# A change to a kernel

A Trainium2 kernel in Tile for eight cores. Each change is traced through the code before it is run; then its result is given, and at the end why.

## The inputs

From the reference program:

~~~python
kernel_name = 'mk_sandwich_d1_jaxref_r8_27681c'
~~~

The reference program's inputs, by name, type and shape, before any split over the cores:

~~~text
L0_attn_x: bfloat16 [16, 256, 256]
L0_attn_wq_codes: bfloat16 [256, 2048]
L0_attn_wq_scales: bfloat16 [8, 2048]
L0_attn_bq: bfloat16 [2048]
L0_attn_wk_codes: bfloat16 [256, 2048]
L0_attn_wk_scales: bfloat16 [8, 2048]
L0_attn_bk: bfloat16 [2048]
L0_attn_wv_codes: bfloat16 [256, 2048]
L0_attn_wv_scales: bfloat16 [8, 2048]
L0_attn_bv: bfloat16 [2048]
L0_attn_wo_codes: bfloat16 [2048, 256]
L0_attn_wo_scales: bfloat16 [64, 256]
L0_attn_bo: bfloat16 [256]
L0_ffn_gate_weight: bfloat16 [64, 256]
L0_ffn_Wg: bfloat16 [64, 176, 256]
L0_ffn_Wu: bfloat16 [64, 176, 256]
L0_ffn_Wd: bfloat16 [64, 256, 176]
L0_ffn_Sg: bfloat16 [352, 256]
L0_ffn_Su: bfloat16 [352, 256]
L0_ffn_Sd: bfloat16 [256, 352]
~~~

## The kernel

This version passes the check below. Parts that the changes do not touch are left out, as marked.

~~~python
import math
import concourse.bass as bass
from concourse import mybir
from concourse.masks import make_identity
FP = mybir.dt.float32
BF = mybir.dt.bfloat16
U32 = mybir.dt.uint32
I32 = mybir.dt.int32
I16 = mybir.dt.int16
ALU = mybir.AluOpType
ACT = mybir.ActivationFunctionType
AX = mybir.AxisListType
PSUM = bass.MemoryType.PSUM
DRAM = bass.MemoryType.DRAM
RG = [list(range(8))]
NH = 16
EPS = 1e-5
def input_shard_spec():
    a = ("core_a", "core_b", "hbm")
    return {
        "L0_ffn_Wg": (a, None, None),
        "L0_ffn_Wu": (a, None, None),
        "L0_ffn_Wd": (a, None, None),
    }
def kernel(tc, ins, outs):
    nc = tc.nc
    out = outs[0]
    pid = nc.partition_id()
    V, S, G, T = nc.vector, nc.scalar, nc.gpsimd, nc.tensor
    dma = nc.sync.dma_start
    x = ins["L0_attn_x"]
    SCALE = 1.0 / math.sqrt(128.0)
    with (
        tc.sbuf_pool(name="per", bufs=1) as per,
        tc.tile_pool(name="wk", bufs=2) as wk,
        tc.tile_pool(name="dr", bufs=1, space=DRAM) as dr,
    ):
        pa_cm = tc.tile_pool(name="pa", bufs=1)
        pa = pa_cm.__enter__()
        ps_cm = tc.tile_pool(name="ps", bufs=2, space=PSUM)
        ps = ps_cm.__enter__()
        def psg(shape, dt=FP, name="g"):
            return ps.tile(shape, dt, tag="g", bufs=3, name=name)
        def pss(shape, dt=FP, name="s"):
            return ps.tile(shape, dt, tag="s", bufs=2, name=name)
        xt = per.tile([128, 4, 256], BF, name="xt")
        for i2 in range(2):
            dma(
                out=xt[:, 2 * i2 : 2 * i2 + 2, :],
                in_=x[bass.ds(pid + 8 * i2, 1)].rearrange("b (t p) d -> p (b t) d", p=128),
            )
        wqkv = {n: [] for n in "qkv"}
        braw = per.tile([48, 128], BF, name="braw")
        for hg in range(4):
            cs = slice(hg * 512, hg * 512 + 512)
            for n in "qkv":
                w = pa.tile([128, 2, 512], BF, name=f"w{n}{hg}")
                sc = pa.tile([128, 512], BF, tag="sc", bufs=12, name="sc")
                q = nc.scalar.dma_start if hg == 0 and n != "v" else dma
                q(out=w[:], in_=ins[f"L0_attn_w{n}_codes"].rearrange("(p k) f -> p k f", k=2)[:, :, cs])
                sv = ins[f"L0_attn_w{n}_scales"][:, cs]
                (nc.scalar.dma_start if hg == 0 and n == "q" else dma)(out=sc[:], in_=sv.unsqueeze(1).to_broadcast([8, 16, 512]))
                (G if n == "v" and hg > 0 else V).tensor_tensor(w[:], w[:], sc[:].unsqueeze(1).to_broadcast([128, 2, 512]), ALU.mult)
                wqkv[n].append(w)
            if hg == 0:
                for i, n in enumerate("qkv"):
                    dma(out=braw[16 * i : 16 * i + 16], in_=ins[f"L0_attn_b{n}"].rearrange("(h d) -> h d", d=128))
        wo = per.tile([128, 16, 256], BF, name="wo")
        dma(out=wo[:], in_=ins["L0_attn_wo_codes"].rearrange("(k p) f -> p k f", p=128))
        sv = ins["L0_attn_wo_scales"].rearrange("(k b) f -> b k f", b=4)
        wosc = pa.tile([128, 16, 256], BF, name="wosc")
        for b in range(4):
            dma(out=wosc[32 * b : 32 * b + 32], in_=sv[b : b + 1].to_broadcast([32, 16, 256]))
        bo = per.tile([1, 256], BF, name="bo")
        dma(out=bo[:], in_=ins["L0_attn_bo"].rearrange("(o f) -> o f", o=1))
        gwr = per.tile([64, 256], BF, name="gwr")
        dma(out=gwr[:], in_=ins["L0_ffn_gate_weight"][:, :])
        sgr = per.tile([88, 4, 256], BF, name="sgr")
        sur = per.tile([88, 4, 256], BF, name="sur")
        sdr = per.tile([128, 2, 352], BF, name="sdr")
        dma(out=sgr[:], in_=ins["L0_ffn_Sg"].rearrange("(k p) f -> p k f", p=88))
        dma(out=sur[:], in_=ins["L0_ffn_Su"].rearrange("(k p) f -> p k f", p=88))
        dma(out=sdr[:], in_=ins["L0_ffn_Sd"].rearrange("(k p) f -> p k f", p=128))
        wgr = per.tile([88, 16, 256], BF, name="wgr")
        wur = per.tile([88, 16, 256], BF, name="wur")
        wdr = per.tile([128, 16, 176], BF, name="wdr")
        dma(out=wgr[:], in_=ins["L0_ffn_Wg"].rearrange("e (k p) f -> p (e k) f", p=88))
        dma(out=wur[:], in_=ins["L0_ffn_Wu"].rearrange("e (k p) f -> p (e k) f", p=88))
        dma(out=wdr[:], in_=ins["L0_ffn_Wd"].rearrange("e (k p) f -> p (e k) f", p=128))
        mhalf = per.tile([128, 4], FP, name="mhalf")
        G.memset(mhalf[:], -0.5)
        def rstd_of(mv, n, name):
            r = wk.tile([128, n], FP, tag="rstd", name=name)
            G.tensor_scalar(r[:], mv[:, :, 1], EPS, None, ALU.add)
            G.tensor_tensor(r[:], r[:], mhalf[:, 0:n], ALU.pow)
            return r
        def stats(mv, i, src):
            st = wk.tile([128, 6], FP, tag="bst", bufs=4, name="bst")
            V.bn_stats(st[:], src)
            V.bn_aggr(mv[:, i, :], st[:])
        ident = per.tile([128, 128], BF, name="ident")
        make_identity(nc, ident[:])
        xn = per.tile([128, 4, 256], BF, name="xn")
        xT = per.tile([128, 2, 512], BF, name="xT")
        for b in range(2):
            mv0 = wk.tile([128, 2, 2], FP, tag="mv", name="mv0")
            for tt in range(2):
                stats(mv0, tt, xt[:, 2 * b + tt, :])
            r0 = rstd_of(mv0, 2, "r0")
            pt = psg([128, 2, 256], BF, name="xTp")
            for tt in range(2):
                t = 2 * b + tt
                V.tensor_scalar(xn[:, t, :], xt[:, t, :], mv0[:, tt, 0:1], r0[:, tt : tt + 1], ALU.subtract, ALU.mult)
                for k in range(2):
                    T.transpose(pt[:, k, tt * 128 : tt * 128 + 128], xn[:, t, :].rearrange("p (c k) -> p k c", k=2)[:, k, :], ident[:])
            S.copy(xT[:, :, b * 256 : b * 256 + 256], pt[:])
        bqk = per.tile([128, 48], FP, name="bqk")
        pt = psg([128, 48], BF, name="bTp")
        T.transpose(pt[:], braw[:], ident[0:48, 0:48])
        V.tensor_copy(bqk[:], pt[:])
        bvT = per.tile([128, 16], BF, name="bvT")
        V.tensor_copy(bvT[:], bqk[:, 32:48])
        identf = per.tile([128, 128], FP, name="identf")
        make_identity(nc, identf[:])
        ones = per.tile([128, 128], BF, name="ones")
        G.memset(ones[:], 1.0)
        tri = per.tile([128, 128], BF, name="tri")
        G.affine_select(out=tri[:], in_=ones[:], pattern=[[1, 128]], compare_op=ALU.is_ge, fill=0.0, base=0, channel_multiplier=-1)
        onesE = per.tile([128, 63], BF, name="onesE")
        G.memset(onesE[:], 0.0)
        G.memset(onesE[:, 31:32], 1.0)
        pcol_i = per.tile([128, 1], I32, name="pcol_i")
        G.iota(pcol_i[:], pattern=[[0, 1]], base=0, channel_multiplier=1)
        pcol = per.tile([128, 1], FP, name="pcol")
        G.tensor_copy(pcol[:], pcol_i[:])
        def fiota(name, shape, pattern, base=0, dt=FP, rr=None, **kw):
            t = per.tile(shape, dt, name=name)
            G.iota(t[:] if rr is None else t[:].rearrange(rr, **kw), pattern=pattern, base=base, channel_multiplier=0, allow_small_or_imprecise_dtypes=True)
            return t
        colE = fiota("colE", [128, 128], [[0, 16], [1, 8]], rr="p (q e) -> p q e", e=8)
        colJ = fiota("colJ", [128, 128], [[1, 16], [0, 8]], rr="p (q e) -> p q e", e=8)
        row_i = per.tile([128, 2], I32, name="row_i")
        V.tensor_scalar(row_i[:, 0:1], pcol_i[:], 7, None, ALU.bitwise_and)
        V.tensor_scalar(row_i[:, 1:2], pcol_i[:], 3, None, ALU.logical_shift_right)
        row = per.tile([128, 2], FP, name="row")
        G.tensor_copy(row[:], row_i[:])
        selE = per.tile([128, 128], BF, name="selE")
        V.tensor_scalar(selE[:], colE[:], row[:, 0:1], None, ALU.is_equal)
        sel = per.tile([128, 128], BF, name="sel")
        V.scalar_tensor_tensor(sel[:], colJ[:], row[:, 1:2], selE[:], ALU.is_gt, ALU.mult)
        HM = per.tile([96, 12, 8], BF, name="HM")
        colH = fiota("colH", [96, 96], [[1, 12], [0, 8]], rr="p (q e) -> p q e", e=8)
        V.tensor_scalar(HM[:].rearrange("p a b -> p (a b)"), colH[:], row[0:96, 1:2], None, ALU.is_equal)
        selX = per.tile([96, 8, 8], BF, name="selX")
        V.tensor_copy(selX[:], selE[0:96, 0:8].unsqueeze(1).to_broadcast([96, 8, 8]))
        hi_pos = per.tile([96, 1], FP, name="hi_pos")
        V.tensor_scalar(hi_pos[:], row[0:96, 1:2], 0.5, None, ALU.is_gt)
        V.tensor_scalar(selX[:, 0, :], selX[:, 0, :], hi_pos[:], None, ALU.mult)
        row0 = per.tile([96, 1], FP, name="row0")
        V.tensor_scalar(row0[:], pcol[0:96], 0.5, None, ALU.is_lt)
        ioH = fiota("ioH", [128, 96], [[1, 12], [0, 8]], dt=I16, rr="p (q e) -> p q e", e=8)
        ioL = fiota("ioL", [128, 64], [[1, 8], [0, 8]], dt=I16, rr="p (q e) -> p q e", e=8)
        jq = [fiota(f"jq{hb}", [128, 16, 64], [[128, 16], [0, 64]], base=128 + 2048 * hb, dt=BF) for hb in range(2)]
        gtab = fiota("gtab", [32, 8, 4], [[2, 8], [16, 2], [1, 2]], rr="p r (a b) -> p r a b", b=2)
        gown = per.tile([32, 4], FP, name="gown")
        V.tensor_copy(gown[:].rearrange("p (o f) -> p o f", o=1), gtab[:, bass.ds(pid, 1), :])
        cf = per.tile([32, 4], BF, name="cf")
        V.tensor_scalar(cf[:], gown[:], pcol[0:32], None, ALU.is_gt)
        coef = per.tile([32, 4, 128], BF, name="coef")
        G.tensor_copy(coef[:], cf[:].unsqueeze(2).to_broadcast([32, 4, 128]))
        allx = dr.tile([4224, 320], BF, name="allx")
        yd = dr.tile([4224, 256], BF, name="yd")
        zz = per.tile([128, 320], BF, name="zz")
        G.memset(zz[:], 0.0)
        dma(out=allx[0:128, :], in_=zz[:])
        dma(out=yd[:].rearrange("(a p) f -> p a f", p=128), in_=zz[:, 0:256].unsqueeze(1).to_broadcast([128, 33, 256]))
        A2 = per.tile([8, 96], FP, name="A2")
        G.memset(A2[:], 0.0)
        oT = per.tile([128, NH, 512], BF, name="oT")
        qk_t = {}
        v_t = {}
        on_t = {}
        vvs = [pa.tile([128, 2, 4, 132], BF, name=f"vv{i}") for i in range(3)]
        for vv in vvs:
            V.memset(vv[:, :, :, 128:129], 1.0)
        def qk_head(b, hg, j):
            if j == 0:
                qk_t[b, hg] = pa.tile([128, 2, 4, 256], BF, tag="qk", bufs=3, name="qk")
            h = hg * 4 + j
            p = psg([128, 2, 256])
            for i, n in enumerate("qk"):
                for k in range(2):
                    T.matmul(p[:, i, :], wqkv[n][hg][:, k, j * 128 : j * 128 + 128], xT[:, k, b * 256 : b * 256 + 256], start=(k == 0), stop=(k == 1))
            for i in range(2):
                if i == 1 and j % 2 == 1:
                    V.tensor_scalar(qk_t[b, hg][:, i, j, :], p[:, i, :], bqk[:, 16 * i + h : 16 * i + h + 1], None, ALU.add)
                else:
                    S.activation(qk_t[b, hg][:, i, j, :], p[:, i, :], ACT.Identity, bias=bqk[:, 16 * i + h : 16 * i + h + 1])
        def v_tile(b, hg, tt):
            if tt == 0:
                v_t[b, hg] = vvs[(b * 4 + hg) % 3]
            t = 2 * b + tt
            p = psg([128, 512])
            for k in range(2):
                T.matmul(p[:], xT[:, k, t * 128 : t * 128 + 128], wqkv["v"][hg][:, k, :], start=(k == 0), stop=(k == 1))
            V.tensor_copy(v_t[b, hg][:, tt, :, 0:128], p[:].rearrange("p (h d) -> p h d", d=128))
        def qkv(b, hg):
            return [lambda j=j: qk_head(b, hg, j) for j in range(4)] + [lambda tt=tt: v_tile(b, hg, tt) for tt in range(2)]
        def scores(b, hg, jp):
            pT = pa.tile([128, 2, 2, 256], BF, tag="pT", bufs=3, name="pT")
            qk = qk_t[b, hg]
            for jj in range(2):
                sp = pss([128, 2, 256], name="sp")
                for kt in range(2):
                    T.matmul(sp[:, kt, :], qk[:, 1, jp * 2 + jj, kt * 128 : kt * 128 + 128], qk[:, 0, jp * 2 + jj, :], start=True, stop=True)
                S.activation(pT[:, jj], sp[:], ACT.Exp, scale=SCALE)
            return pT
        def av(b, hg, jp, pT, qt):
            vt = v_t[b, hg]
            if jp == 0 and qt == 0:
                on_t[b, hg] = wk.tile([128, 2, 4, 128], BF, tag="on", bufs=2, name="on")
            on = on_t[b, hg]
            op = ps.tile([128, 2, 129], FP, tag="o", bufs=2, name="op")
            for jj in range(2):
                for kt in range(2):
                    T.matmul(op[:, jj, :], pT[:, jj, kt, qt * 128 : qt * 128 + 128], vt[:, kt, jp * 2 + jj, 0:129], start=(kt == 0), stop=(kt == 1))
            rec = wk.tile([128, 2, 1], FP, tag="rec", bufs=4, name="rec")
            V.reciprocal(rec[:], op[:, :, 128:129])
            V.tensor_tensor(on[:, qt, jp * 2 : jp * 2 + 2, :], op[:, :, 0:128], rec[:].to_broadcast([128, 2, 128]), ALU.mult)
        def otr(b, hg):
            on = on_t[b, hg]
            for qt in range(2):
                tp = psg([128, 4, 128], BF, name="oTp")
                for j in range(4):
                    T.transpose(tp[:, j, :], on[:, qt, j, :], ident[:])
                c0 = b * 256 + qt * 128
                (S.copy if qt == 0 else V.tensor_copy)(oT[:, hg * 4 : hg * 4 + 4, c0 : c0 + 128], tp[:])
        bo2 = per.tile([1, 2, 2, 256], BF, name="bo2")
        def out_bias():
            pb_ = psg([1, 256], name="bvo")
            for h in range(NH):
                T.matmul(pb_[:], bvT[:, h : h + 1], wo[:, h, :], start=(h == 0), stop=(h == NH - 1))
            bf = wk.tile([1, 2, 256], FP, tag="bf", bufs=1, name="bf")
            V.tensor_tensor(bf[:, 0, :], pb_[:], bo[:], ALU.add)
            V.tensor_copy(bo2[:, 0, 0, :], bf[:, 0, :])
            V.tensor_tensor(bf[:, 1, :], bf[:, 0, :], bo2[:, 0, 0, :], ALU.subtract)
            V.tensor_copy(bo2[:, 1, 0, :], bf[:, 1, :])
            V.tensor_copy(bo2[:, :, 1, :], bo2[:, :, 0, :])
        ap_t = {}
        def oproj(b, h0, h1):
            if h0 == 0:
                ap_t[b] = ps.tile([128, 2, 256], FP, tag="ap", bufs=1, name="ap")
                for i in range(2):
                    T.matmul(ap_t[b][:].rearrange("p a f -> p (a f)"), ones[0:1, :], bo2[:, i].rearrange("p a f -> p (a f)"), start=(i == 0), stop=False)
            for h in range(h0, h1):
                for tt in range(2):
                    t = 2 * b + tt
                    T.matmul(ap_t[b][:, tt, :], oT[:, h, t * 128 : t * 128 + 128], wo[:, h, :], start=False, stop=(h == NH - 1 and tt == 1))
        x1 = per.tile([128, 4, 256], FP, name="x1")
        xw = per.tile([128, 4, 320], BF, name="xw")
        xbT = per.tile([128, 2, 512], BF, name="xbT")
        mask = per.tile([128, 4, 64], BF, name="mask")
        wts = per.tile([128, 4, 64], FP, name="wts")
        gT = per.tile([128, 2, 64], FP, name="gT")
        mall = [per.tile([128, 8, 128], BF, name=f"mall{b}") for b in range(2)]
        def gate_weights():
            gst = wk.tile([64, 6], FP, tag="gst", name="gst")
            V.bn_stats(gst[:], gwr[:])
            gmv = wk.tile([64, 2], FP, tag="gmv", name="gmv")
            V.bn_aggr(gmv[:], gst[:])
            gwc = wk.tile([64, 256], FP, tag="gwc", bufs=1, name="gwc")
            V.tensor_scalar(gwc[:], gwr[:], gmv[:, 0:1], None, ALU.subtract)
            pt = psg([128, 2, 64], FP, name="gTp")
            for k in range(2):
                T.transpose(pt[:, k, :], gwc[:, k * 128 : k * 128 + 128], identf[0:64, 0:64])
            S.copy(gT[:], pt[:])
        def post(b):
            t0 = 2 * b
            ts = slice(t0, t0 + 2)
            p = ap_t[b]
            mv = wk.tile([128, 2, 2], FP, tag="mv", name="mv")
            for tt in range(2):
                stats(mv, tt, p[:, tt, :])
            r = rstd_of(mv, 2, "ra")
            yield
            for tt in range(2):
                V.tensor_scalar(x1[:, t0 + tt, :], p[:, tt, :], mv[:, tt, 0:1], r[:, tt : tt + 1], ALU.subtract, ALU.mult)
            V.tensor_add(x1[:, ts, :], x1[:, ts, :], xt[:, ts, :])
            yield
            xfT = wk.tile([128, 2, 256], FP, tag="xfT", bufs=1, name="xfT")
# ... lines 291 to 296 left out
            mv2 = wk.tile([128, 2, 2], FP, tag="mv2", name="mv2")
# ... lines 298 to 305 left out
            nmx = wk.tile([128, 2], FP, tag="nmx", name="nmx")
# ... lines 307 to 309 left out
            ex = wk.tile([128, 2, 64], FP, tag="ex", name="ex")
            sm = wk.tile([128, 2], FP, tag="sm", name="sm")
# ... lines 312 to 314 left out
            gm = wk.tile([128, 2, 8], FP, tag="gm", name="gm")
            V.tensor_reduce(gm[:], ex[:].rearrange("p t (g e) -> p t g e", e=8), AX.X, ALU.max)
            gs = wk.tile([128, 2, 8], FP, tag="gs", name="gs")
            gk = wk.tile([128, 2, 8], FP, tag="gk", name="gk")
# ... lines 319 to 321 left out
            em = wk.tile([128, 2, 64], FP, tag="em", name="em")
# ... lines 323 to 326 left out
            es = wk.tile([128, 2, 8], FP, tag="es", name="es")
# ... lines 328 to 334 left out
            rs = wk.tile([128, 2], FP, tag="rs", name="rs")
# ... lines 336 to 353 left out
        totB = [per.tile([128, 128], BF, name=f"totB{hb}") for hb in range(2)]
        A = [per.tile([96, 2, 12, 8], BF, name=f"A{hb}") for hb in range(2)]
        lv = [per.tile([128, 8], FP, name=f"lv{hb}") for hb in range(2)]
        def route(hb):
            m8 = wk.tile([128, 16, 8], BF, name="m8", tag="m8", bufs=1)
            V.tensor_copy(m8[:], mall[hb][:].rearrange("p r (i e) -> p (r i) e", e=64)[:, :, bass.ds(pid * 8, 8)])
            m8f = m8[:].rearrange("p q e -> p (q e)")
            pp = psg([128, 128], name="totp")
            T.matmul(pp[:], m8f, ones[:], start=True, stop=True)
            V.tensor_copy(totB[hb][:], pp[:])
            yield
            pos = psg([128, 128], name="pos")
            T.matmul(pos[:], tri[:], m8f, start=True, stop=False)
            if hb == 1:
                T.matmul(pos[:], totB[0][:], selE[:], start=False, stop=False)
            T.matmul(pos[:], totB[hb][:], sel[:], start=False, stop=True)
            yield
            code = wk.tile([128, 3, 128], I16, name="code", tag="code", bufs=1)
            V.tensor_tensor(code[:, 0, :], pos[:], m8f, ALU.mult)
            V.tensor_scalar(code[:, 1, :], code[:, 0, :], 3, None, ALU.logical_shift_right)
            V.tensor_scalar(code[:, 2, :], code[:, 0, :], 7, None, ALU.bitwise_and)
            yield
            H = wk.tile([128, 16, 12, 8], BF, name="H", tag="H", bufs=1)
            L = wk.tile([128, 16, 2, 64], BF, name="L", tag="L", bufs=1)
            Lo = wk.tile([128, 16, 64], BF, name="Lo", tag="Lo", bufs=1)
            V.tensor_tensor(
                Lo[:].rearrange("p q (l e) -> p q l e", e=8),
                code[:, 2, :].rearrange("p (q e) -> p q e", e=8).unsqueeze(2).to_broadcast([128, 16, 8, 8]),
                ioL[:].rearrange("p (h e) -> p h e", e=8).unsqueeze(1).to_broadcast([128, 16, 8, 8]), ALU.is_equal,
            )
            V.tensor_tensor(
                H[:], code[:, 1, :].rearrange("p (q e) -> p q e", e=8).unsqueeze(2).to_broadcast([128, 16, 12, 8]),
                ioH[:].rearrange("p (h e) -> p h e", e=8).unsqueeze(1).to_broadcast([128, 16, 12, 8]), ALU.is_equal,
            )
            V.tensor_scalar(L[:, :, 0, :], Lo[:], pcol[:], None, ALU.mult)
            V.tensor_tensor(L[:, :, 1, :], jq[hb][:], Lo[:], ALU.mult)
            yield
            tk = psg([96, 2, 64], name="tk")
            for q in range(16):
                T.matmul(
                    tk[:].rearrange("p a b -> p (a b)"), H[:, q].rearrange("p a b -> p (a b)"), L[:, q].rearrange("p a b -> p (a b)"),
                    start=(q == 0), stop=(q == 15),
                )
            yield
            mq = wk.tile([128, 16, 8], FP, name="mq", tag="mq", bufs=1)
            V.tensor_tensor(mq[:], m8[:], jq[hb][:, :, 0:8], ALU.mult)
            V.tensor_reduce(lv[hb][:], mq[:].rearrange("p q e -> p e q"), AX.X, ALU.max)
            tkm = wk.tile([96, 2, 8, 8], FP, name="tkm", tag="tkm", bufs=1)
            V.tensor_tensor(
                tkm[:], tk[:].rearrange("p a (l e) -> p a l e", e=8),
                selX[:].unsqueeze(1).to_broadcast([96, 2, 8, 8]), ALU.mult,
            )
            tr = wk.tile([96, 2, 8], FP, name="tr", tag="tr")
            V.tensor_reduce(tr[:], tkm[:], AX.X, ALU.add)
            V.tensor_tensor(
                A[hb][:], tr[:].unsqueeze(2).to_broadcast([96, 2, 12, 8]),
                HM[:].unsqueeze(1).to_broadcast([96, 2, 12, 8]), ALU.mult,
            )
            yield
        ms = tc.manual_schedule()
        ms.__enter__()
        for f in qkv(0, 0):
            f()
        units = [(b, hg, jp) for b in range(2) for hg in range(4) for jp in range(2)]
        order = [(b, hg) for b in range(2) for hg in range(4)]
        pTs = {}
        side = []
        def advance(n=1):
            for _ in range(n):
                while side:
                    try:
                        next(side[0])
                        break
                    except StopIteration:
                        side.pop(0)
        def side0():
            yield from post(0)
            yield
            yield
            yield from route(0)
        def bias_side():
            for c in range(4):
                V.tensor_tensor(wo[:, 4 * c : 4 * c + 4], wo[:, 4 * c : 4 * c + 4], wosc[:, 4 * c : 4 * c + 4], ALU.mult)
                yield
            out_bias()
            yield
            gate_weights()
            yield
        todo = []
        for u in range(18):
            if u < 16:
                b, hg, jp = units[u]
                if jp == 0:
                    n = u // 2 + 1
                    todo = qkv(*order[n]) if n < 8 else []
                pTs[u] = scores(b, hg, jp)
                if todo:
                    todo[0 if jp == 0 else 2]()
                    todo[4 + jp]()
            advance()
            if 1 <= u < 17:
                av(*units[u - 1], pTs[u - 1], 0)
            if u < 16 and todo:
                todo[1 if jp == 0 else 3]()
            if 1 <= u < 17:
                av(*units[u - 1], pTs[u - 1], 1)
            if u >= 2 and u % 2 == 0:
                otr(*order[u // 2 - 1])
            if u >= 3 and u % 2 == 1:
                ob_, ohg = order[(u - 3) // 2]
                oproj(ob_, 4 * ohg, 4 * ohg + 4)
            if u == 0:
                side.append(bias_side())
            if u == 9:
                side.append(side0())
            if u != 0:
                advance()
        advance(100)
        ms.__exit__(None, None, None)
        with tc.high_priority():
            p1 = post(1)
            for _ in p1:
                pass
        pa_cm.__exit__(None, None, None)
        pb_cm = tc.tile_pool(name="pb", bufs=1, reuse_waits="tile")
        pb = pb_cm.__enter__()
        wgT = pb.tile([128, 8, 2, 176], BF, name="wgT")
        wuT = pb.tile([128, 8, 2, 176], BF, name="wuT")
        wdT = pb.tile([88, 8, 2, 256], BF, name="wdT")
        sgT = pb.tile([128, 2, 352], BF, name="sgT")
        suT = pb.tile([128, 2, 352], BF, name="suT")
        sdT = pb.tile([88, 4, 256], BF, name="sdT")
        def fill_gu(raw, dst, e):
            pt = pss([128, 2, 2, 176], BF, name="wTp")
            for ee in range(2):
                for k in range(2):
                    for m in range(2):
                        T.transpose(pt[:, ee, k, m * 88 : m * 88 + 88], raw[:, (e + ee) * 2 + m, k * 128 : k * 128 + 128], ident[0:88, 0:88])
            S.copy(dst[:, e : e + 2], pt[:])
        def fill_d(e):
            pt = pss([88, 2, 2, 256], BF, name="wdTp")
            for ee in range(2):
                for m in range(2):
                    for k in range(2):
                        T.transpose(pt[:, ee, m, k * 128 : k * 128 + 128], wdr[:, (e + ee) * 2 + k, m * 88 : m * 88 + 88], ident[:])
            S.copy(wdT[:, e : e + 2], pt[:])
        def fill_s(raw, dst):
            pt = pss([128, 2, 352], BF, name="sTp")
            for k in range(2):
                for m in range(4):
                    T.transpose(pt[:, k, m * 88 : m * 88 + 88], raw[:, m, k * 128 : k * 128 + 128], ident[0:88, 0:88])
            S.copy(dst[:], pt[:])
        def fill_sd():
            pt = pss([88, 4, 256], BF, name="sdTp")
            for m in range(4):
                for k in range(2):
                    T.transpose(pt[:, m, k * 128 : k * 128 + 128], sdr[:, k, m * 88 : m * 88 + 88], ident[:])
            S.copy(sdT[:], pt[:])
        hs = pb.tile([88, 4, 512], BF, name="hs")
        def fill_shared(m):
            gp = pss([88, 512], name="sgp")
            up = pss([88, 512], name="sup")
            for dst, w in ((gp, sgT), (up, suT)):
                for k in range(2):
                    T.matmul(dst[:], w[:, k, m * 88 : m * 88 + 88], xbT[:, k, :], start=(k == 0), stop=(k == 1))
            sg = pb.tile([88, 512], FP, tag="ssg", name="ssg", bufs=2)
            S.activation(sg[:], gp[:], ACT.Silu)
            V.tensor_tensor(hs[:, m, :], sg[:], up[:], ALU.mult)
        fills = [lambda e=e, r=r, d=d: fill_gu(r, d, e) for e in range(0, 8, 2) for r, d in ((wgr, wgT), (wur, wuT))]
        fills += [lambda: fill_s(sgr, sgT), lambda: fill_s(sur, suT)]
        fills += [lambda e=e: fill_d(e) for e in range(0, 8, 2)] + [fill_sd]
        def fill(n):
            for _ in range(n):
                if fills:
                    fills.pop(0)()
# ... lines 529 to 540 left out
        lm = pb.tile([8, 1], FP, name="lm")
# ... lines 542 to 549 left out
        e1 = pb.tile([96, 16], FP, name="e1")
        ixf = ixp[:].rearrange("p a b -> p (a b)")
        V.scalar_tensor_tensor(e1[:], ixf, 0.5, pcol[0:96].to_broadcast([96, 16]), ALU.is_lt, ALU.mult)
        idx = pb.tile([96, 2, 8], U32, name="idx")
        V.tensor_tensor(idx[:].rearrange("p a b -> p (a b)"), ixf, e1[:], ALU.add)
        lt = pb.tile([64, 256], BF, name="lt")
        gts = []
        for e in range(8):
            gt = pb.tile([96, 320], BF, tag="gt", bufs=8, name="gt")
# ... lines 559 to 566 left out
        ob = pb.tile([96, 8, 256], BF, name="ob")
        wt8 = pb.tile([96, 8], FP, name="wt8")
        def down(e, ac):
            dp = psg([96, 256], name="dp")
            for m in range(2):
                T.matmul(dp[:], ac[:, m, :], wdT[:, e, m, :], start=(m == 0), stop=(m == 1))
            S.activation(ob[:, e, :], dp[:], ACT.Copy, scale=wt8[:, e : e + 1])
            G.indirect_dma_start(out=yd[:], out_offset=bass.IndirectOffsetOnAxis(ap=idx[:, 0, e : e + 1], axis=0), in_=ob[:, e, :], in_offset=None, bounds_check=4223, compute_op=ALU.add)
        pend = None
        for e in range(8):
# ... lines 577 to 579 left out
            xeT = pb.tile([128, 2, 96], BF, tag="xeT", bufs=4, name="xeT")
# ... lines 581 to 589 left out
            sg = pb.tile([88, 2, 96], FP, tag="sg", bufs=4, name="sg")
            S.activation(sg[:], gu[:, 0], ACT.Silu)
            ac = pb.tile([88, 2, 96], BF, tag="ac", bufs=4, name="ac")
            V.tensor_tensor(ac[:], sg[:], gu[:, 1], ALU.mult)
            pend = ac
        down(7, pend)
        with tc.collective(replica_groups=RG, shared_outs=[lt[:]], sems=1) as cc:
            (rsem,) = cc.sems
            inc = cc.remote_dma_broadcast_einops(lt[:], ob[0:1, :, :], remote_sem=rsem, repeat="R p e f -> S (R e) (p f)")
            cc.wait_inc(rsem, inc, acquire=[lt[:]])
        tq = psg([32, 64], name="tq")
        for q in range(32):
            hb, j = q // 16, q % 16
            mq = mall[hb][:].rearrange("p r (i e) -> p (r i) e", e=64)
            T.matmul(tq[:], onesE[:, 31 - q : 63 - q], mq[:, j, :], start=(q == 0), stop=(q == 31))
        tqs = pb.tile([32, 64], BF, name="tqs")
        V.tensor_copy(tqs[:], tq[:])
        po = psg([128, 4, 64], name="po")
        for t in range(4):
            T.matmul(po[:, t, :], coef[:, t, :], tqs[:], start=True, stop=False)
            T.matmul(po[:, t, :], tri[:], mask[:, t, :], start=False, stop=True)
        wov = pb.tile([128, 4, 64], BF, name="wov")
        V.scalar_tensor_tensor(wov[:].rearrange("p t e -> p (t e)"), po[:].rearrange("p t e -> p (t e)"), 95.5, wts[:].rearrange("p t e -> p (t e)"), ALU.is_gt, ALU.mult)
        woT = pb.tile([64, 512], BF, name="woT")
        pt = psg([64, 512], BF, name="woTp")
        for t in range(4):
            T.transpose(pt[:, t * 128 : t * 128 + 128], wov[:, t, :], ident[:])
        V.tensor_copy(woT[:], pt[:])
        yps = []
        zrow = pb.tile([1, 512], BF, name="zrow")
        V.memset(zrow[:], 0.0)
        for i2 in range(2):
            yp = ps.tile([128, 2, 256], FP, tag="o", bufs=2, name="yp")
            yps.append(yp)
            T.matmul(yp[:].rearrange("p a b -> p (a b)"), ones[0:1, :], zrow[:], start=True, stop=False)
            for tt in range(2):
                t = 2 * i2 + tt
                for m in range(4):
                    T.matmul(yp[:, tt, :], hs[:, m, t * 128 : t * 128 + 128], sdT[:, m, :], start=False, stop=False)
        ya = [pb.tile([128, 8, 2, 256], BF, name=f"ya{i2}") for i2 in range(2)]
        for i2 in range(2):
            ysrc = yd[128 + i2 * 2048 : 128 + i2 * 2048 + 2048, :].rearrange("(s i p) f -> s i p f", s=8, i=2)
            with tc.collective(replica_groups=RG, shared_outs=[ya[i2][:]], sems=1) as cc:
                (rsem,) = cc.sems
                inc = cc.remote_dma_broadcast_einops(ya[i2][:], ysrc, remote_sem=rsem, rearrange="R S i p f -> S p R i f")
                cc.wait_inc(rsem, inc, acquire=[ya[i2][:]])
        res = pb.tile([128, 4, 256], BF, name="res")
        allr = pb.tile([128, 8, 4, 256], BF, name="allr")
        for i2 in range(2):
            yp = yps[i2]
            for tt in range(2):
                t = 2 * i2 + tt
                T.matmul(yp[:, tt, :], woT[:, t * 128 : t * 128 + 128], lt[:], start=False, stop=False)
                for rr in range(8):
                    T.matmul(yp[:, tt, :], ident[:], ya[i2][:, rr, tt, :], start=False, stop=(tt == 1 and rr == 7))
            mv = wk.tile([128, 2, 2], FP, tag="mv", name="mvy")
            for tt in range(2):
                stats(mv, tt, yp[:, tt, :])
            r = rstd_of(mv, 2, "ry")
            yn = pb.tile([128, 2, 256], FP, tag="yn", name="yn", bufs=2)
            for tt in range(2):
# ... lines 651 to 662 left out
~~~

## The check

Each version is built for the chip and then run in the instruction-level simulator with its race detector on. The run must end, and the outputs must be finite and agree with the reference within bounds. A version can fail by a data race, a semaphore race, a deadlock, NaN or inf, wrong values, a read of memory that it has not written, or a refusal by the build. The simulator fills memory that was never written with NaN and refuses most reads of bytes that still belong to an earlier tile. Tile gives a tile its slot at its first write; tiles of one tag take their slots in the order in which the code first writes them, while other ready work may be reordered; a deadlock over slots is found when the kernel is built. The race detector takes semaphore waits and drains, with what follows from them, as order. Queue order serves between TensorE's matmuls and transposes, except in the row-tile case below; on another engine it does not order a compute instruction's write after an earlier compute instruction's read, whatever the distance. It also counts as data races, when nothing orders them, two engines on one PSUM bank and 32-partition quadrant, reads included; two matmuls from different row tiles of one tiling mode into one bank and quadrant; and two Pool instructions in which different Q7 cores both read or both write the same 16 partitions, the cores being counted from each operand's start partition. A wait on an engine's compute instruction covers its earlier compute instructions. Most reads of SBUF or PSUM bytes last written under another tensor's name are refused, padding included.

## Change 1, to the kernel above

~~~diff
--- before.py
+++ after.py
@@ -50,6 +50,7 @@
                 in_=x[bass.ds(pid + 8 * i2, 1)].rearrange("b (t p) d -> p (b t) d", p=128),
             )
         wqkv = {n: [] for n in "qkv"}
+        scq = {n: [] for n in "qkv"}
         braw = per.tile([48, 128], BF, name="braw")
         for hg in range(4):
             cs = slice(hg * 512, hg * 512 + 512)
@@ -60,8 +61,8 @@
                 q(out=w[:], in_=ins[f"L0_attn_w{n}_codes"].rearrange("(p k) f -> p k f", k=2)[:, :, cs])
                 sv = ins[f"L0_attn_w{n}_scales"][:, cs]
                 (nc.scalar.dma_start if hg == 0 and n == "q" else dma)(out=sc[:], in_=sv.unsqueeze(1).to_broadcast([8, 16, 512]))
-                (G if n == "v" and hg > 0 else V).tensor_tensor(w[:], w[:], sc[:].unsqueeze(1).to_broadcast([128, 2, 512]), ALU.mult)
                 wqkv[n].append(w)
+                scq[n].append(sc)
             if hg == 0:
                 for i, n in enumerate("qkv"):
                     dma(out=braw[16 * i : 16 * i + 16], in_=ins[f"L0_attn_b{n}"].rearrange("(h d) -> h d", d=128))
@@ -87,8 +88,6 @@
         dma(out=wgr[:], in_=ins["L0_ffn_Wg"].rearrange("e (k p) f -> p (e k) f", p=88))
         dma(out=wur[:], in_=ins["L0_ffn_Wu"].rearrange("e (k p) f -> p (e k) f", p=88))
         dma(out=wdr[:], in_=ins["L0_ffn_Wd"].rearrange("e (k p) f -> p (e k) f", p=128))
-        mhalf = per.tile([128, 4], FP, name="mhalf")
-        G.memset(mhalf[:], -0.5)
         def rstd_of(mv, n, name):
             r = wk.tile([128, n], FP, tag="rstd", name=name)
             G.tensor_scalar(r[:], mv[:, :, 1], EPS, None, ALU.add)
@@ -98,15 +97,26 @@
             st = wk.tile([128, 6], FP, tag="bst", bufs=4, name="bst")
             V.bn_stats(st[:], src)
             V.bn_aggr(mv[:, i, :], st[:])
+        def deq(n, hg, eng):
+            w = wqkv[n][hg]
+            eng.tensor_tensor(w[:], w[:], scq[n][hg][:].unsqueeze(1).to_broadcast([128, 2, 512]), ALU.mult)
+        ms = tc.manual_schedule()
+        ms.__enter__()
+        mhalf = per.tile([128, 4], FP, name="mhalf")
+        G.memset(mhalf[:], -0.5)
         ident = per.tile([128, 128], BF, name="ident")
         make_identity(nc, ident[:])
         xn = per.tile([128, 4, 256], BF, name="xn")
         xT = per.tile([128, 2, 512], BF, name="xT")
+        mvx = []
         for b in range(2):
             mv0 = wk.tile([128, 2, 2], FP, tag="mv", name="mv0")
             for tt in range(2):
                 stats(mv0, tt, xt[:, 2 * b + tt, :])
-            r0 = rstd_of(mv0, 2, "r0")
+            mvx.append((mv0, rstd_of(mv0, 2, "r0")))
+        deq("q", 0, V)
+        for b in range(2):
+            mv0, r0 = mvx[b]
             pt = psg([128, 2, 256], BF, name="xTp")
             for tt in range(2):
                 t = 2 * b + tt
@@ -114,68 +124,89 @@
                 for k in range(2):
                     T.transpose(pt[:, k, tt * 128 : tt * 128 + 128], xn[:, t, :].rearrange("p (c k) -> p k c", k=2)[:, k, :], ident[:])
             S.copy(xT[:, :, b * 256 : b * 256 + 256], pt[:])
-        bqk = per.tile([128, 48], FP, name="bqk")
-        pt = psg([128, 48], BF, name="bTp")
-        T.transpose(pt[:], braw[:], ident[0:48, 0:48])
-        V.tensor_copy(bqk[:], pt[:])
+            if b == 0:
+                deq("k", 0, V)
+                bqk = per.tile([128, 48], FP, name="bqk")
+                bt = psg([128, 48], BF, name="bTp")
+                T.transpose(bt[:], braw[:], ident[0:48, 0:48])
+                V.tensor_copy(bqk[:], bt[:])
+                deq("v", 0, V)
         bvT = per.tile([128, 16], BF, name="bvT")
         V.tensor_copy(bvT[:], bqk[:, 32:48])
-        identf = per.tile([128, 128], FP, name="identf")
-        make_identity(nc, identf[:])
-        ones = per.tile([128, 128], BF, name="ones")
-        G.memset(ones[:], 1.0)
-        tri = per.tile([128, 128], BF, name="tri")
-        G.affine_select(out=tri[:], in_=ones[:], pattern=[[1, 128]], compare_op=ALU.is_ge, fill=0.0, base=0, channel_multiplier=-1)
-        onesE = per.tile([128, 63], BF, name="onesE")
-        G.memset(onesE[:], 0.0)
-        G.memset(onesE[:, 31:32], 1.0)
-        pcol_i = per.tile([128, 1], I32, name="pcol_i")
-        G.iota(pcol_i[:], pattern=[[0, 1]], base=0, channel_multiplier=1)
-        pcol = per.tile([128, 1], FP, name="pcol")
-        G.tensor_copy(pcol[:], pcol_i[:])
-        def fiota(name, shape, pattern, base=0, dt=FP, rr=None, **kw):
-            t = per.tile(shape, dt, name=name)
-            G.iota(t[:] if rr is None else t[:].rearrange(rr, **kw), pattern=pattern, base=base, channel_multiplier=0, allow_small_or_imprecise_dtypes=True)
-            return t
-        colE = fiota("colE", [128, 128], [[0, 16], [1, 8]], rr="p (q e) -> p q e", e=8)
-        colJ = fiota("colJ", [128, 128], [[1, 16], [0, 8]], rr="p (q e) -> p q e", e=8)
-        row_i = per.tile([128, 2], I32, name="row_i")
-        V.tensor_scalar(row_i[:, 0:1], pcol_i[:], 7, None, ALU.bitwise_and)
-        V.tensor_scalar(row_i[:, 1:2], pcol_i[:], 3, None, ALU.logical_shift_right)
-        row = per.tile([128, 2], FP, name="row")
-        G.tensor_copy(row[:], row_i[:])
-        selE = per.tile([128, 128], BF, name="selE")
-        V.tensor_scalar(selE[:], colE[:], row[:, 0:1], None, ALU.is_equal)
-        sel = per.tile([128, 128], BF, name="sel")
-        V.scalar_tensor_tensor(sel[:], colJ[:], row[:, 1:2], selE[:], ALU.is_gt, ALU.mult)
-        HM = per.tile([96, 12, 8], BF, name="HM")
-        colH = fiota("colH", [96, 96], [[1, 12], [0, 8]], rr="p (q e) -> p q e", e=8)
-        V.tensor_scalar(HM[:].rearrange("p a b -> p (a b)"), colH[:], row[0:96, 1:2], None, ALU.is_equal)
-        selX = per.tile([96, 8, 8], BF, name="selX")
-        V.tensor_copy(selX[:], selE[0:96, 0:8].unsqueeze(1).to_broadcast([96, 8, 8]))
-        hi_pos = per.tile([96, 1], FP, name="hi_pos")
-        V.tensor_scalar(hi_pos[:], row[0:96, 1:2], 0.5, None, ALU.is_gt)
-        V.tensor_scalar(selX[:, 0, :], selX[:, 0, :], hi_pos[:], None, ALU.mult)
-        row0 = per.tile([96, 1], FP, name="row0")
-        V.tensor_scalar(row0[:], pcol[0:96], 0.5, None, ALU.is_lt)
-        ioH = fiota("ioH", [128, 96], [[1, 12], [0, 8]], dt=I16, rr="p (q e) -> p q e", e=8)
-        ioL = fiota("ioL", [128, 64], [[1, 8], [0, 8]], dt=I16, rr="p (q e) -> p q e", e=8)
-        jq = [fiota(f"jq{hb}", [128, 16, 64], [[128, 16], [0, 64]], base=128 + 2048 * hb, dt=BF) for hb in range(2)]
-        gtab = fiota("gtab", [32, 8, 4], [[2, 8], [16, 2], [1, 2]], rr="p r (a b) -> p r a b", b=2)
-        gown = per.tile([32, 4], FP, name="gown")
-        V.tensor_copy(gown[:].rearrange("p (o f) -> p o f", o=1), gtab[:, bass.ds(pid, 1), :])
-        cf = per.tile([32, 4], BF, name="cf")
-        V.tensor_scalar(cf[:], gown[:], pcol[0:32], None, ALU.is_gt)
-        coef = per.tile([32, 4, 128], BF, name="coef")
-        G.tensor_copy(coef[:], cf[:].unsqueeze(2).to_broadcast([32, 4, 128]))
-        allx = dr.tile([4224, 320], BF, name="allx")
-        yd = dr.tile([4224, 256], BF, name="yd")
-        zz = per.tile([128, 320], BF, name="zz")
-        G.memset(zz[:], 0.0)
-        dma(out=allx[0:128, :], in_=zz[:])
-        dma(out=yd[:].rearrange("(a p) f -> p a f", p=128), in_=zz[:, 0:256].unsqueeze(1).to_broadcast([128, 33, 256]))
-        A2 = per.tile([8, 96], FP, name="A2")
-        G.memset(A2[:], 0.0)
+        for hg in range(1, 4):
+            deq("v", hg, G)
+        identf = ones = tri = onesE = pcol_i = pcol = colE = colJ = row_i = row = selE = sel = HM = colH = selX = hi_pos = row0 = ioH = ioL = jq = gtab = gown = cf = coef = allx = yd = zz = A2 = None
+        def const_side():
+            nonlocal identf, ones, tri, onesE, pcol_i, pcol, colE, colJ, row_i, row, selE, sel, HM, colH, selX, hi_pos, row0, ioH, ioL, jq, gtab, gown, cf, coef, allx, yd, zz, A2
+            identf = per.tile([128, 128], FP, name="identf")
+            make_identity(nc, identf[:])
+            ones = per.tile([128, 128], BF, name="ones")
+            G.memset(ones[:], 1.0)
+            yield
+            tri = per.tile([128, 128], BF, name="tri")
+            G.affine_select(out=tri[:], in_=ones[:], pattern=[[1, 128]], compare_op=ALU.is_ge, fill=0.0, base=0, channel_multiplier=-1)
+            onesE = per.tile([128, 63], BF, name="onesE")
+            G.memset(onesE[:], 0.0)
+            yield
+            G.memset(onesE[:, 31:32], 1.0)
+            pcol_i = per.tile([128, 1], I32, name="pcol_i")
+            G.iota(pcol_i[:], pattern=[[0, 1]], base=0, channel_multiplier=1)
+            pcol = per.tile([128, 1], FP, name="pcol")
+            yield
+            G.tensor_copy(pcol[:], pcol_i[:])
+            def fiota(name, shape, pattern, base=0, dt=FP, rr=None, **kw):
+                t = per.tile(shape, dt, name=name)
+                G.iota(t[:] if rr is None else t[:].rearrange(rr, **kw), pattern=pattern, base=base, channel_multiplier=0, allow_small_or_imprecise_dtypes=True)
+                return t
+            colE = fiota("colE", [128, 128], [[0, 16], [1, 8]], rr="p (q e) -> p q e", e=8)
+            colJ = fiota("colJ", [128, 128], [[1, 16], [0, 8]], rr="p (q e) -> p q e", e=8)
+            row_i = per.tile([128, 2], I32, name="row_i")
+            yield
+            V.tensor_scalar(row_i[:, 0:1], pcol_i[:], 7, None, ALU.bitwise_and)
+            V.tensor_scalar(row_i[:, 1:2], pcol_i[:], 3, None, ALU.logical_shift_right)
+            row = per.tile([128, 2], FP, name="row")
+            G.tensor_copy(row[:], row_i[:])
+            yield
+            selE = per.tile([128, 128], BF, name="selE")
+            V.tensor_scalar(selE[:], colE[:], row[:, 0:1], None, ALU.is_equal)
+            sel = per.tile([128, 128], BF, name="sel")
+            V.scalar_tensor_tensor(sel[:], colJ[:], row[:, 1:2], selE[:], ALU.is_gt, ALU.mult)
+            yield
+            HM = per.tile([96, 12, 8], BF, name="HM")
+            colH = fiota("colH", [96, 96], [[1, 12], [0, 8]], rr="p (q e) -> p q e", e=8)
+            V.tensor_scalar(HM[:].rearrange("p a b -> p (a b)"), colH[:], row[0:96, 1:2], None, ALU.is_equal)
+            yield
+            selX = per.tile([96, 8, 8], BF, name="selX")
+            V.tensor_copy(selX[:], selE[0:96, 0:8].unsqueeze(1).to_broadcast([96, 8, 8]))
+            hi_pos = per.tile([96, 1], FP, name="hi_pos")
+            V.tensor_scalar(hi_pos[:], row[0:96, 1:2], 0.5, None, ALU.is_gt)
+            yield
+            V.tensor_scalar(selX[:, 0, :], selX[:, 0, :], hi_pos[:], None, ALU.mult)
+            row0 = per.tile([96, 1], FP, name="row0")
+            V.tensor_scalar(row0[:], pcol[0:96], 0.5, None, ALU.is_lt)
+            ioH = fiota("ioH", [128, 96], [[1, 12], [0, 8]], dt=I16, rr="p (q e) -> p q e", e=8)
+            yield
+            ioL = fiota("ioL", [128, 64], [[1, 8], [0, 8]], dt=I16, rr="p (q e) -> p q e", e=8)
+            jq = [fiota(f"jq{hb}", [128, 16, 64], [[128, 16], [0, 64]], base=128 + 2048 * hb, dt=BF) for hb in range(2)]
+            gtab = fiota("gtab", [32, 8, 4], [[2, 8], [16, 2], [1, 2]], rr="p r (a b) -> p r a b", b=2)
+            gown = per.tile([32, 4], FP, name="gown")
+            V.tensor_copy(gown[:].rearrange("p (o f) -> p o f", o=1), gtab[:, bass.ds(pid, 1), :])
+            yield
+            cf = per.tile([32, 4], BF, name="cf")
+            V.tensor_scalar(cf[:], gown[:], pcol[0:32], None, ALU.is_gt)
+            coef = per.tile([32, 4, 128], BF, name="coef")
+            G.tensor_copy(coef[:], cf[:].unsqueeze(2).to_broadcast([32, 4, 128]))
+            yield
+            allx = dr.tile([4224, 320], BF, name="allx")
+            yd = dr.tile([4224, 256], BF, name="yd")
+            zz = per.tile([128, 320], BF, name="zz")
+            G.memset(zz[:], 0.0)
+            yield
+            dma(out=allx[0:128, :], in_=zz[:])
+            dma(out=yd[:].rearrange("(a p) f -> p a f", p=128), in_=zz[:, 0:256].unsqueeze(1).to_broadcast([128, 33, 256]))
+            A2 = per.tile([8, 96], FP, name="A2")
+            G.memset(A2[:], 0.0)
+            yield
         oT = per.tile([128, NH, 512], BF, name="oT")
         qk_t = {}
         v_t = {}
@@ -235,6 +266,8 @@
                     T.transpose(tp[:, j, :], on[:, qt, j, :], ident[:])
                 c0 = b * 256 + qt * 128
                 (S.copy if qt == 0 else V.tensor_copy)(oT[:, hg * 4 : hg * 4 + 4, c0 : c0 + 128], tp[:])
+        zrow = per.tile([1, 512], BF, name="zrow")
+        V.memset(zrow[:], 0.0)
         bo2 = per.tile([1, 2, 2, 256], BF, name="bo2")
         def out_bias():
             pb_ = psg([1, 256], name="bvo")
@@ -250,12 +283,14 @@
         def oproj(b, h0, h1):
             if h0 == 0:
                 ap_t[b] = ps.tile([128, 2, 256], FP, tag="ap", bufs=1, name="ap")
-                for i in range(2):
-                    T.matmul(ap_t[b][:].rearrange("p a f -> p (a f)"), ones[0:1, :], bo2[:, i].rearrange("p a f -> p (a f)"), start=(i == 0), stop=False)
+                T.matmul(ap_t[b][:].rearrange("p a f -> p (a f)"), ones[0:1, :], zrow[:], start=True, stop=False)
             for h in range(h0, h1):
                 for tt in range(2):
                     t = 2 * b + tt
-                    T.matmul(ap_t[b][:, tt, :], oT[:, h, t * 128 : t * 128 + 128], wo[:, h, :], start=False, stop=(h == NH - 1 and tt == 1))
+                    T.matmul(ap_t[b][:, tt, :], oT[:, h, t * 128 : t * 128 + 128], wo[:, h, :], start=False, stop=False)
+            if h1 == NH:
+                for i in range(2):
+                    T.matmul(ap_t[b][:].rearrange("p a f -> p (a f)"), ones[0:1, :], bo2[:, i].rearrange("p a f -> p (a f)"), start=False, stop=(i == 1))
         x1 = per.tile([128, 4, 256], FP, name="x1")
         xw = per.tile([128, 4, 320], BF, name="xw")
         xbT = per.tile([128, 2, 512], BF, name="xbT")
@@ -410,10 +445,6 @@
                 HM[:].unsqueeze(1).to_broadcast([96, 2, 12, 8]), ALU.mult,
             )
             yield
-        ms = tc.manual_schedule()
-        ms.__enter__()
-        for f in qkv(0, 0):
-            f()
         units = [(b, hg, jp) for b in range(2) for hg in range(4) for jp in range(2)]
         order = [(b, hg) for b in range(2) for hg in range(4)]
         pTs = {}
@@ -431,16 +462,14 @@
             yield
             yield
             yield from route(0)
-        def bias_side():
-            for c in range(4):
-                V.tensor_tensor(wo[:, 4 * c : 4 * c + 4], wo[:, 4 * c : 4 * c + 4], wosc[:, 4 * c : 4 * c + 4], ALU.mult)
-                yield
-            out_bias()
-            yield
-            gate_weights()
-            yield
+        for f in qkv(0, 0):
+            f()
+        side.append(const_side())
         todo = []
-        for u in range(18):
+        for u in range(19):
+            if u < 6 and u % 2 == 0:
+                deq("q", u // 2 + 1, V)
+                deq("k", u // 2 + 1, V)
             if u < 16:
                 b, hg, jp = units[u]
                 if jp == 0:
@@ -450,6 +479,8 @@
                 if todo:
                     todo[0 if jp == 0 else 2]()
                     todo[4 + jp]()
+            if u >= 3 and u % 2 == 1:
+                otr(*order[(u - 3) // 2])
             advance()
             if 1 <= u < 17:
                 av(*units[u - 1], pTs[u - 1], 0)
@@ -457,17 +488,22 @@
                 todo[1 if jp == 0 else 3]()
             if 1 <= u < 17:
                 av(*units[u - 1], pTs[u - 1], 1)
-            if u >= 2 and u % 2 == 0:
-                otr(*order[u // 2 - 1])
-            if u >= 3 and u % 2 == 1:
-                ob_, ohg = order[(u - 3) // 2]
+            if u >= 4 and u % 2 == 0:
+                ob_, ohg = order[(u - 4) // 2]
                 oproj(ob_, 4 * ohg, 4 * ohg + 4)
-            if u == 0:
-                side.append(bias_side())
-            if u == 9:
+            if 3 <= u < 7:
+                c = u - 3
+                V.tensor_tensor(wo[:, 4 * c : 4 * c + 4], wo[:, 4 * c : 4 * c + 4], wosc[:, 4 * c : 4 * c + 4], ALU.mult)
+            if u == 7:
+                out_bias()
+            if u == 8:
+                gate_weights()
+            if u == 10:
+                advance(100)
                 side.append(side0())
-            if u != 0:
-                advance()
+            advance()
+            if u in (2, 3):
+                advance(2)
         advance(100)
         ms.__exit__(None, None, None)
         with tc.high_priority():
@@ -616,8 +652,6 @@
             T.transpose(pt[:, t * 128 : t * 128 + 128], wov[:, t, :], ident[:])
         V.tensor_copy(woT[:], pt[:])
         yps = []
-        zrow = pb.tile([1, 512], BF, name="zrow")
-        V.memset(zrow[:], 0.0)
         for i2 in range(2):
             yp = ps.tile([128, 2, 256], FP, tag="o", bufs=2, name="yp")
             yps.append(yp)
~~~

### Trace

1. The hunks, in order.
 - `scq` lists the `sc` tiles (pa, tag `sc`, bufs=12). The scale multiply of `w` leaves the load loop.
 - `mhalf` moves down. `deq(n, hg, eng)` is new, and `tc.manual_schedule()` is now entered before `mhalf`.
 - Both batches' `mv0`/`r0` are computed first (wk tags `mv`, `rstd`, `bst`), with `deq` calls placed between. The bias transpose becomes `bt` (tag `g`) inside b == 0.
 - `deq("v", 1..3, G)` follows. The constants from `identf` to `A2` go into a generator `const_side` with `nonlocal`, DRAM tiles `allx`, `yd` included.
 - `zrow` moves from pb to per. `oproj` opens with a zero matmul and adds `bo2` at the end (tag `ap`, one bank).
 - The loop becomes `range(19)`: `otr` on odd u, `oproj` on even u from 4, `wo` scaling at u=3..6, `out_bias` at 7, `gate_weights` at 8, `side0` appended at 10. `bias_side` and the old entry of the schedule go.

2. Python scoping. `nonlocal identf, ones, ...` needs each name bound in `kernel`, and the chained `= None` binds them; its list matches the nonlocal list. `fiota` is now local to the generator, and every printed call is inside it. `deq` reads `wqkv` and `scq`, filled by the load loop. `rstd_of` closes over `mhalf`, assigned before its first call. `ms` is entered once and exited once. No unbound name on the printed lines.

3. Is every weight scaled before a matmul reads it? hg=0: `deq("q",0,V)`, then k and v in the b == 0 pass, all traced before `for f in qkv(0, 0)`. For v, hg 1..3 are traced on G before the loop. For q and k, the loop scales hg = u//2+1 at u=0, 2, 4. At u=0, `todo = qkv(*order[1])` and `todo[0]()` come after the `deq` lines; u=2 gives order[2], u=4 order[3]. From u=6, order[4] is (1,0), which reuses hg=0. Each of the twelve tiles is scaled exactly once: 3 + 3 + 6. In-place reading and writing by one instruction is what the earlier line did too, with the same operands and engines able to take them (SBUF only, so G is legal).

4. `sc` slots: twelve tiles are now all live until their `deq`. Four hg times three n is 12, and bufs=12, so no load needs a release. This closes.

5. wk slots at the start. Two `mv0` tiles are written before the first is read by the normalising `V.tensor_scalar`, and two `rstd` tiles likewise. The pool has bufs=2, so both pairs fit exactly. A third, in `post(0)`, comes after both passes. `bst` has 4 slots and four uses. Could engines wait in a circle? V order: stats of both, `deq q`, normalise b=0. G order: `mhalf`, identity, rstd of both, with the v scaling only later. V waits on G's `r0`, and G's `r0` waits only on V's earlier stats. No cycle.

6. PSUM tag `g` early: `pt` b=0, `bt`, `pt` b=1, each read by S or V right after its transposes in trace order. `bt` is BF, as its transpose input is, and reads `ident[0:48, 0:48]`. `bqk` is written before `bvT` reads it.

7. The generator's progress by hand. It has 13 yields: 1 `identf`/`ones`, 2 `tri`, 4 `pcol`/`colE`/`colJ`, 5 `row`, 6 `selE`/`sel`, 9 `row0`/`ioH`, 10 `ioL`/`jq`, 11 `coef`, 12 `zz` memset, 13 the two DMAs and `A2`. Advances: u=0 gives 2, u=1 reaches 4, u=2 adds 1+1+2 for 8, u=3 reaches 12, u=4 finishes it.
 First readers outside the generator: `ones` in `oproj` at u=4, written at u=0. `identf` in `gate_weights` at u=8. `pcol`, `sel`, `jq` in `route`, after u=10. Within the generator, `row_i` (stage 5) follows the `pcol_i` iota (3), `selX[:,0]` (9) follows the `selX` copy (8), and the DMAs follow the `zz` memset. At u=10, `advance(100)` with an empty `side` simply falls through. `allx` and `yd` exist before `post(0)` and the scatter.

8. `otr` timing. `on_t` of order[i] is filled by `av` for units 2i and 2i+1, at u=2i+1 and 2i+2. `otr(order[(u-3)//2])` runs at u=2i+3, after both. That same trip's `av` first writes the tile of order[i+1], in the other of two `on` slots. The tile of order[i+2] is first written at u=2i+5, after `otr(i)`. At u=3 i=0; at u=11 i=4; at u=17 i=7, so all eight run.

9. `oproj` timing: u=2i+4, i=0 at u=4 through i=7 at u=18, always one trip after its `otr`. At u=18 `scores` and `av` are guarded by `u < 16` and `u < 17`. `wo` chunk c is scaled at u=c+3: chunk 0 at 3 before heads 0..3 at 4; chunk 1 at 4 before u=6; chunk 2 at 5 before u=8; chunk 3 at 6 before u=10. `out_bias` at 7 reads all sixteen heads, after chunk 3. Good in every trip.

10. The accumulation group. `T.matmul(..., zrow[:], start=True, stop=False)` covers [128, 512] FP, one full 2 KiB bank, so has_written is cleared and then set on all columns. By the Trainium skill's page on PSUM, a matmul without first_mm adds where the bit is set, so the heads accumulate. At `h1 == NH` two matmuls add `bo2[:, 0]` and `bo2[:, 1]`; only the last has stop. For b=0 that is u=10, after `out_bias` at 7; for b=1, u=18. Is the bias counted once? The old opening pair is gone, so yes. Does a K=1 matmul after K=128 ones cross row tiles? The old code followed K=1 by K=128 in the same bank, and `yp` follows K=128 `ident` by K=64 `lt` there, so small row counts after large ones already occur; these are also different tiling modes, whereas the race named by the check is two row tiles of one mode.

11. The single `ap` slot. `ap_t[1]` is first written at u=12. `side0` takes one stage at u=10, two at u=11, one at u=12 before `oproj`: four stages. Before the change it had one at u=9, two at u=10, one at u=11 ahead of `oproj` at u=11: also four. The printed reads of `p` are in stages 1 and 2. `post` is partly left out, but its stage count ahead of the slot's rewrite is equal, so a later unseen read would meet the same order.

12. `zrow` in per: `V.memset(zrow[:], 0.0)` precedes u=4 and no later line rewrites it, so the `yp` matmuls read zeros under the same name. Growth in the early phase is 1 KiB; per, pa and wk add to roughly 180 to 190 KiB against about 208.

13. Pool neighbours: the moved G instructions all start at partition 0, so a given core keeps its partitions. `V.tensor_copy(gown...)` with `bass.ds(pid, 1)` is inside the manual schedule now; `route(0)` already used `bass.ds(pid * 8, 8)` on V there.

14. Weighing. No step left a fault standing. The riskiest new access is the late bias matmul on `bo2`; `if u == 7: out_bias()` ahead of u=10 closes it, with `ones` closed by stage 1 of `const_side`. The residual doubt is in builder behaviour over the longer manual region. The forecast is a pass.

Verdict before the run: it passes the check (chance of passing: 86 in 100).

### Result

The version passed the check.

## Why change 1 passed

A near version read memory that it had not written, or went out of bounds:

~~~text
concourse.bass_interp.WorkerFailure: Worker process crashed during simulation: 1 (exit code 1), 2 (exit code 1), 3 (exit code 1), 4 (exit code 1), 5 (exit code 1), 6 (exit code 1), 7 (exit code 1), 8 (exit code 1)
Worker 1 raised RuntimeError: Attempt to read data for sbuf tensor bo2_259 (id: 60) accessed memory that's uninitialized
(The other workers' errors are in this exception's `raised`, and on stderr.)
~~~

From that version to this one (the hunks that bear on the fault; one other is left out):

~~~diff
--- before.py
+++ after.py
@@ -267,4 +267,6 @@
                 c0 = b * 256 + qt * 128
                 (S.copy if qt == 0 else V.tensor_copy)(oT[:, hg * 4 : hg * 4 + 4, c0 : c0 + 128], tp[:])
+        zrow = per.tile([1, 512], BF, name="zrow")
+        V.memset(zrow[:], 0.0)
         bo2 = per.tile([1, 2, 2, 256], BF, name="bo2")
         def out_bias():
@@ -282,10 +284,12 @@
             if h0 == 0:
                 ap_t[b] = ps.tile([128, 2, 256], FP, tag="ap", bufs=1, name="ap")
-                for i in range(2):
-                    T.matmul(ap_t[b][:].rearrange("p a f -> p (a f)"), ones[0:1, :], bo2[:, i].rearrange("p a f -> p (a f)"), start=(i == 0), stop=False)
+                T.matmul(ap_t[b][:].rearrange("p a f -> p (a f)"), ones[0:1, :], zrow[:], start=True, stop=False)
             for h in range(h0, h1):
                 for tt in range(2):
                     t = 2 * b + tt
-                    T.matmul(ap_t[b][:, tt, :], oT[:, h, t * 128 : t * 128 + 128], wo[:, h, :], start=False, stop=(h == NH - 1 and tt == 1))
+                    T.matmul(ap_t[b][:, tt, :], oT[:, h, t * 128 : t * 128 + 128], wo[:, h, :], start=False, stop=False)
+            if h1 == NH:
+                for i in range(2):
+                    T.matmul(ap_t[b][:].rearrange("p a f -> p (a f)"), ones[0:1, :], bo2[:, i].rearrange("p a f -> p (a f)"), start=False, stop=(i == 1))
         x1 = per.tile([128, 4, 256], FP, name="x1")
         xw = per.tile([128, 4, 320], BF, name="xw")
@@ -459,16 +463,7 @@
             yield
             yield from route(0)
-        def bias_side():
-            for c in range(4):
-                V.tensor_tensor(wo[:, 4 * c : 4 * c + 4], wo[:, 4 * c : 4 * c + 4], wosc[:, 4 * c : 4 * c + 4], ALU.mult)
-                yield
-            out_bias()
-            yield
-            gate_weights()
-            yield
         for f in qkv(0, 0):
             f()
         side.append(const_side())
-        side.append(bias_side())
         todo = []
         for u in range(19):
@@ -497,4 +492,11 @@
                 ob_, ohg = order[(u - 4) // 2]
                 oproj(ob_, 4 * ohg, 4 * ohg + 4)
+            if 3 <= u < 7:
+                c = u - 3
+                V.tensor_tensor(wo[:, 4 * c : 4 * c + 4], wo[:, 4 * c : 4 * c + 4], wosc[:, 4 * c : 4 * c + 4], ALU.mult)
+            if u == 7:
+                out_bias()
+            if u == 8:
+                gate_weights()
             if u == 10:
                 advance(100)
~~~

The place most easily broken is `bo2`, written late by `out_bias()` and read by TensorE in `oproj`. Tile derives dependencies in the order in which the code writes the instructions, so a read written before its producer gets no wait.

In this version the bias matmuls stand under `if h1 == NH:`. For b=0 that is u=10, and `if u == 7:` runs `out_bias()` three trips earlier; the scaling of `wo` at u=3 to 6 precedes it. The group is opened instead by `zrow[:], start=True`, and `V.memset(zrow[:], 0.0)` precedes the loop. `ones` comes from the first stage of `const_side`.

In the near version `oproj` read `bo2` at `h0 == 0`, so at u=4. `bias_side` was queued behind `const_side` in `side`, and `advance` moves only the head of the list. `const_side` has 13 yields and ends only in u=4 or later, so `out_bias()`, which follows four more yields, was traced after that read. The message names exactly this: `bo2_259` "accessed memory that's uninitialized". The rule is in the message and the check; the order is in the code.

On a chip. No chip run of this version is shown, and a pass in the simulator leaves that open.

The trace in hindsight. Steps 9 and 10 decided it: `out_bias` at 7 ahead of the bias matmuls at 10.

Step 7: "u=1 reaches 4" is right, and so are 8 and 12 by the added `advance(2)` at u=2 and 3.

Step 11 is right in "u=12 before `oproj`: four stages". `side0` is appended at u=10 before that trip's last `advance()`: one, two at u=11, one at u=12, so four is right on the new side; the old count of one, two, one is right too. The count therefore stands, but what stages 3 and later read rests on left-out lines of `post`, as the step says.

Step 12's total of 180 to 190 KiB is an estimate, not a sum. The pass settles the doubt over the longer manual region, in the simulator.

To carry over. When producers are moved into generators advanced from a queue inside a manually ordered loop, count the trip at which each tile is first written and compare it with the trip of its first reader.
